# A change to a kernel

A Trainium2 kernel in raw Bass. Each change is traced through the code before it is run; then its result is given, and at the end why.

## The inputs

The reference program's inputs, by name, type and shape:

~~~text
x: float32 [8, 96, 64, 64]
L0_conv_in_proj_w: float32 [384, 96]
L0_conv_conv_w: float32 [192, 1, 4]
L0_conv_conv_b: float32 [192]
L0_conv_x_proj_w: float32 [38, 192]
L0_conv_dt_proj_w: float32 [192, 6]
L0_conv_dt_proj_b: float32 [192]
L0_conv_A_log: float32 [192, 16]
L0_conv_D: float32 [192]
L0_conv_out_proj_w: float32 [96, 192]
L0_conv_ln_gamma: float32 [96]
L0_conv_ln_beta: float32 [96]
L1_attn_Wqkv: float32 [96, 288]
L1_attn_bqkv: float32 [288]
L1_attn_Wff: float32 [96, 96]
L1_attn_bff: float32 [96]
L1_ffn_W1: float32 [384, 96]
L1_ffn_b1: float32 [384]
L1_ffn_W2: float32 [96, 384]
L1_ffn_b2: float32 [96]
~~~

## The kernel

This version passes the check below. Parts that the changes do not touch are left out, as marked.

~~~python
import numpy as np
import concourse.bass as bass
from concourse import mybir
from contextlib import ExitStack
B, C, L = 8, 96, 4096
INNER, STATE, TAPS, RANK = 192, 16, 4, 6
HEADS, HIDDEN = 6, 384
T = 512
CH = L // T
HALO = TAPS - 1
S = T + 1
LOW = 128
HIGH = INNER - LOW
NSUB = 4
QUADS = 6
QUAD = 4
BLOCKS = QUADS * QUAD
LEAD = 2
ROW = C * L // 128
GT = ROW // CH
FIRST = 3
ZS = 3
XS = 3
LINEAR = 40.0
H = T // 2
W2 = T + H
SPIN = 256
AHEAD = 2
# ... lines 29 to 34 stand in the diff
NDA = 2
FEED_PE = [("apply", 0), ("up1", 4), ("down", 5), ("var", 2), ("up0", 3), ("up2", 3), ("cen", 1)]
FEED_ACT = [("hc1", 4), ("yc", 5), ("ln", 2), ("rs", 2), ("hc0", 3), ("sq", 1), ("hc2", 3)]
FEED_DVE = [("q8", 3), ("x2", 0), ("hb0", 4), ("hb2", 4), ("hb1", 4), ("h8", 4), ("yb", 5)]
OVER = 1
def build(nc, I, cols, out):
    f32, f16 = mybir.dt.float32, mybir.dt.float16
    fp8 = mybir.dt.float8e5
    ALU = mybir.AluOpType
# ... lines 44 to 46 left out
    with ctx:
# ... lines 48 to 51 left out
        def sem(name):
            return ctx.enter_context(nc.semaphore(name))
        LAST = B * CH - 1
# ... lines 55 to 65 left out
        def place(k):
            return (k if known(k) else k.c) % CH
        def there(k):
            return not known(k) or 0 <= k <= LAST
        def early(k):
            return not known(k) or 0 <= k <= LAST - CH
        def leading(k):
            return 0 < k < CH + 1
        def inside(k):
# ... lines 75 to 80 stand in the diff
            return k * per + more if known(k) else k.first[per] + (k.c * per + more)
        def kept(k):
            return count(k, 16, 16 * (CH + 2) + 16)
        class Progress:
            def __init__(self, name, per=1, exists=there):
                self.sem, self.per, self.exists = sem(name), per, exists
            def at(self, k, n=None):
                return count(k, self.per, LEAD * self.per + (self.per if n is None else n))
        class ByBatch(Progress):
            def at(self, k, n=None):
                return batch(k) * self.per + (LEAD * self.per + (self.per if n is None else n))
        class Ahead(Progress):
            def at(self, k):
                return count(k, 1, LEAD + 1 - FIRST * CH)
        R = sb("R", [128, QUADS, QUAD, S])
        flat = R[:, :, :, :].rearrange("p s q t -> p (s q t)")
        gx = [flat[:, n * ROW:(n + 1) * ROW].rearrange("p (k t) -> p k t", t=T) for n in range(FIRST)]
        stage = flat[:, FIRST * ROW:QUADS * QUAD * S]
# ... lines 99 to 113 left out
        wz, cb, dsk, wx, one_row, dtw = (W[n] for n in ("wz_in", "conv_b", "D", "wx", "one_row", "dtw"))
# ... lines 115 to 142 left out
        Bs = sb("Bs", [128, 2, 2, T])
# ... lines 144 to 147 left out
        us = sb("us", [128, QUADS, T])
        D = sb("D", [128, NDBU, QUAD, T + 1])[:, :, :, 0:T]
        bc_d = nc.dram_tensor("bc_d", (2, 2, STATE, T), f32).ap()
        lo_d = nc.dram_tensor("lo_d", (2, 2, 32, QUAD, T), f32).ap()
# ... lines 152 to 176 left out
        Y, PB, G0, G1, G2, G3 = bank("Y"), bank("PB"), bank("G0"), bank("G1"), bank("G2"), bank("G3")
# ... lines 178 to 180 left out
        gx_in = [sem("gx_in0"), sem("gx_in1"), sem("gx_in2"), sem("gx_in3")]
        g_stats = sem("g_stats")
        s_in = sem("s_in")
        passed = sem("passed")
        x_in, xq_in = sem("x_in"), sem("xq_in")
        bc_out, sp_out = sem("bc_out"), [sem("dl_out"), sem("du_out")]
        b_in = [sem("b_in0"), sem("b_in1")]
        c_in = [sem("c_in0"), sem("c_in1")]
# ... lines 189 to 194 stand in the diff
        x1_in, th_in = sem("x1_in"), sem("th_in")
        late_x, late_t = sem("late_x"), sem("late_t")
        normed = Progress("normed")
        gset = ByBatch("gset")
        gn_mean, gn_dev = Ahead("gn_mean"), Ahead("gn_dev")
        gn_aggr, gn_mm, gn_act = ByBatch("gn_aggr"), ByBatch("gn_mm", 2), ByBatch("gn_act", 6, later)
        front_mm = Progress("front_mm", 4)
        front_ev = Progress("front_ev", 4)
        silued = Progress("silued", 2)
        back_mm = Progress("back_mm", 3)
        st_done = Progress("st_done")
        sp_done = Progress("sp_done", 3)
        dl_done, du_done = Progress("dl_done"), Progress("du_done")
        exp_done = Progress("exp_done", BLOCKS)
        b_put = Progress("b_put", 3)
        dbu_d, dbu_p = Progress("dbu_d", 3), Progress("dbu_p", 3)
        scanned = Progress("scanned", BLOCKS)
        hc_done = Progress("hc_done", QUADS)
        summed = Progress("summed", QUADS)
        skipped = Progress("skipped")
        gated = Progress("gated", 2)
        post_mm = Progress("post_mm", 6)
        post_act = Progress("post_act", 5)
        post_ln = Progress("post_ln", 2)
        post_dve = Progress("post_dve", 4)
        fold_mm, fold_ev = ByBatch("fold_mm", 4), ByBatch("fold_ev", 4, early)
        f_apply, last_tokens = sem("f_apply"), sem("last_tokens")
        f_x2, f_cen, f_sq, f_var = (Progress(n, 1, inside) for n in ("f_x2", "f_cen", "f_sq", "f_var"))
        f_ln, f_rs, f_q8 = (Progress(n, 1, inside) for n in ("f_ln", "f_rs", "f_q8"))
        f_up, f_h16, f_hb, f_h8 = (
            Progress("f_up", 3, inside), Progress("f_h16", 3, inside), Progress("f_hb", 3, inside),
            Progress("f_h8", 1, inside))
        f_down, f_y16, f_yb, f_out = (Progress(n, 1, inside) for n in ("f_down", "f_y16", "f_yb", "f_out"))
        by_act = [normed, gset, gn_mean, gn_dev, gn_act, front_ev, silued, st_done, sp_done, b_put, exp_done, post_act,
                  post_ln, f_sq, f_ln, f_rs, f_h16, f_hb, f_h8, f_y16, f_yb]
        by_dve = [gn_aggr, dl_done, dbu_d, scanned, gated, post_dve, f_q8, f_out, fold_ev]
        by_pe = [gn_mm, front_mm, back_mm, summed, skipped, post_mm, fold_mm, f_x2, f_cen, f_var, f_up, f_down]
        by_pool = [du_done, dbu_p, hc_done]
        def credit(eng, sems):
            for s in sems:
                eng.sem_inc(s.sem, LEAD * s.per)
        block = ctx.enter_context(nc.Block())
        def own_wait(eng):
            eng.sem_inc(passed, 1)
        EXP_LN, SILU = "natural_log_exp_and_others", "silu_and_others"
        PERS = (1, 2, 3, 4, 5, 6, 16, BLOCKS, 32)
        def iterations(eng, iteration, begin=-AHEAD, end=LAST + 1 + ON):
            for g in range(begin, end):
                iteration(g)
        def freed(progress, k, n=None):
            if not progress.exists(k):
# ... lines 246 to 251 stand in the diff
            for s in range(len(ks) + max(lag for _, lag in order)):
                for name, lag in order:
                    if 0 <= s - lag < len(ks):
                        steps[name](ks[s - lag])
        LEFT = list(range(LAST + 1 - CH - OVER, LAST + 1))
        LATE_CEN, LATE_VAR, LATE_UP, LATE_APPLY, LATE_DOWN = (G0, G1), G2, (DA[0], DA[1], Y), PB, G3
        def x1_of(m):
            if known(m) and m == LAST:
                return x1[:, :]
            return xt[:, m % XS, :] if early(m) else tx[:, place(m), :]
        def tokens_of(m):
            if known(m) and m == LAST:
# ... lines 264 to 269 left out
        def low(buf, s):
            return buf[:, 0:QUAD, :]
        def high(buf):
            return buf[:, QUAD:QUADS, :].unsqueeze(1).to_broadcast([128, 2, 2, T])
        def shaped(quad, s):
            return quad if s in LOWS else quad.rearrange("p (w i) t -> p w i t", i=2)
        def of_states(buf, s):
            if s in LOWS:
                h, w = LOWS[s]
                return buf[:, h, w, :].unsqueeze(1).to_broadcast([128, QUAD, T])
            return buf[:, HIGHS[s], :, :].unsqueeze(2).to_broadcast([128, 2, 2, T])
# ... lines 281 to 283 left out
        def _(sp_eng):
# ... lines 285 to 307 left out
            def load_stats(k):
                sp_eng.wait_ge(gn_dev.sem, gn_dev.at(k - 1))
# ... lines 310 to 312 left out
            def keep_x1(k):
                if not known(k) or k < LAST:
                    sp_eng.wait_ge(post_dve.sem, post_dve.at(k, 2))
# ... lines 316 to 318 left out
            def keep_th(k):
                if not known(k) or k < LAST:
                    sp_eng.wait_ge(post_dve.sem, post_dve.at(k, 3))
# ... lines 322 to 324 left out
            def spill_bc(k):
                sp_eng.wait_ge(st_done.sem, st_done.at(k))
                if there(k - 2):
                    for n in range(2):
                        sp_eng.wait_ge(b_in[n], count(k - 2, 16, 16))
                        sp_eng.wait_ge(c_in[n], count(k - 2, 16, 16))
# ... lines 331 to 336 left out
            def spill(k, w):
                done, src, spread_in = ((dl_done, dl, d_in), (du_done, du, u_in))[w]
                p = place(k) % 2
                sp_eng.wait_ge(done.sem, done.at(k))
                if there(k - 2):
                    for n in range(2):
                        sp_eng.wait_ge(spread_in[n], count(k - 2, 16, 16))
                sp_eng.dma_start(lo_d[p, w].rearrange("e i t -> (e i) t"), src[:, part(0)]).then_inc(sp_out[w], 16)
                spill_high(p, w, src)
            def first_spills():
# ... lines 347 to 349 left out
                for w, done, src in ((0, dl_done, dl), (1, du_done, du)):
                    sp_eng.wait_ge(done.sem, done.at(0))
                    sp_eng.sem_inc(sp_out[w], 16)
                    spill_high(0, w, src)
            def copies(src, n):
                return src.rearrange("e i t -> e (i t)").unsqueeze(1).to_broadcast([32, NSUB, n * T])
            def spread(k, w, n, dst, landed):
# ... lines 357 to 359 left out
                else:
                    sp_eng.wait_ge(sp_out[w], count(k, 48, 48))
                if n == 0:
                    sp_eng.dma_start(dst[:, 0:QUAD, :], copies(lo_d[p, w], QUAD)).then_inc(landed[0], 16)
                else:
                    sp_eng.dma_start(dst[:, QUAD:QUADS, :], copies(hi_d[p, w], 2)).then_inc(landed[1], 16)
            def spread_delta(k, n):
                sp_eng.wait_ge(exp_done.sem, exp_done.at(k - 1, (4, 6)[n] * QUAD))
                spread(k, 0, n, ds, d_in)
            def spread_du(k, n):
                if n == 0:
                    sp_eng.wait_ge(dbu_d.sem, dbu_d.at(k - 1))
                sp_eng.wait_ge(dbu_p.sem, dbu_p.at(k - 1, 1 + 2 * n))
                spread(k, 1, n, us, u_in)
# ... lines 374 to 376 left out
            def load_b(k, n):
                sp_eng.wait_ge(bc_out, count(k, 16, 16))
                sp_eng.wait_ge(dbu_d.sem, dbu_d.at(k - 1, 2 + n))
                sp_eng.wait_ge(dbu_p.sem, dbu_p.at(k - 1, 2 + n))
                sp_eng.dma_start(Bs[:, n, :, :].rearrange("p w t -> p (w t)"),
                                 states(place(k) % 2, 0, n)).then_inc(b_in[n], 16)
            def load_c(k, n):
                sp_eng.wait_ge(bc_out, count(k, 16, 16))
# ... lines 385 to 400 left out
            def store(m):
                sp_eng.wait_ge(f_out.sem, f_out.at(m))
# ... lines 403 to 405 left out
            def load_late():
                sp_eng.wait_ge(summed.sem, summed.at(LAST))
                sp_eng.wait_ge(x1_out, kept(LAST - 1))
                sp_eng.wait_ge(th_out, kept(LAST - 1))
# ... lines 410 to 413 left out
            def iteration(g):
# ... lines 415 to 461 left out
                if known(g) and g == LAST + 1:
                    load_late()
            iterations(sp_eng, iteration)
            for m in LEFT[OVER:]:
                sp_eng.wait_ge(f_out.sem, f_out.at(m))
                t = place(m) * T
                sp_eng.dma_start(out[batch(m), :, t:t + T], x1_of(m)).then_inc(o_out, 16)
            sp_eng.wait_ge(o_out, kept(LAST))
        @block.gpsimd
        def _(pool):
            credit(nc.gpsimd, by_pool)
            def first_delta_u():
                pool.wait_ge(dl_low, 1)
                pool.wait_ge(silued.sem, silued.at(0, 1))
                nc.gpsimd.tensor_tensor(du[:, part(0)], dl[:, part(0)], u[:, 0, part(0)], ALU.mult).then_inc(du_low, 1)
                pool.wait_ge(dl_done.sem, dl_done.at(0))
                nc.gpsimd.tensor_tensor(du[:, part(1)], dl[:, part(1)], u[:, 0, part(1)], ALU.mult).then_inc(du_done.sem, 1)
            def delta_u(k):
# ... lines 480 to 482 left out
                    pool.wait_ge(low_out[1], 16)
                pool.wait_ge(dl_done.sem, dl_done.at(k))
                pool.wait_ge(silued.sem, silued.at(k, 1))
                if there(k - 1):
                    pool.wait_ge(sp_out[1], count(k - 1, 48, 48))
                nc.gpsimd.tensor_tensor(du[:, :], dl[:, :], u[:, place(k) % 2, :], ALU.mult)\
                    .then_inc(du_done.sem, 1)
            def inputs(k, s, done=dbu_p.sem):
# ... lines 491 to 496 stand in the diff
                pool.wait_ge(scanned.sem, scanned.at(k, QUAD * (s + 1)))
                pool.wait_ge(c_in[pair(s)], count(k, 16, 16))
                nc.gpsimd.tensor_tensor(shaped(R[:, s, :, 0:T], s), shaped(R[:, s, :, 1:S], s), of_states(Cs, s),
                                        ALU.mult).then_inc(hc_done.sem, 1)
            def iteration(g):
                if there(g - 1):
                    product(g - 1, 5)
                if there(g):
# ... lines 505 to 518 left out
            def late_result(m):
                pool.wait_ge(f_yb.sem, f_yb.at(m))
                pool.wait_ge(f_x2.sem, f_x2.at(m))
                nc.gpsimd.tensor_tensor(x1_of(m), y16[:, :], x1_of(m), ALU.add).then_inc(f_out.sem, 1)
# ... lines 523 to 525 left out
        def _(act):
            credit(nc.scalar, by_act)
# ... lines 528 to 534 left out
            def chunk_mean(k):
                act.wait_ge(s_in, count(k, 16, 16 - 16 * FIRST * CH))
                if place(k) == 0:
                    act.wait_ge(gn_aggr.sem, gn_aggr.at(k - CH))
                i, j = place(k) // 2, 3 * (place(k) % 2)
                nc.scalar.activation(xg[:, :], xg[:, :], ACT.Identity, scale=1.0 / GT,
                                     accum_out=bsa[:, i, j + 1:j + 2]).then_inc(gn_mean.sem, 1)
            def chunk_dev(k):
                act.wait_ge(gn_mean.sem, gn_mean.at(k))
                i, j = place(k) // 2, 3 * (place(k) % 2)
                nc.scalar.activation(xg[:, :], xg[:, :], ACT.Square, scale=-1.0 * GT, bias=bsa[:, i, j + 1:j + 2],
                                     accum_out=bsa[:, i, j + 2:j + 3]).then_inc(gn_dev.sem, 1)
            def group_square(k, src, n):
                if n == 1:
                    act.wait_ge(gn_mm.sem, gn_mm.at(k, 1))
                    nc.scalar.activation(gt[:, 0:1], src[:, 0:1], ACT.Square).then_inc(gn_act.sem, 1)
                else:
                    act.wait_ge(gn_act.sem, gn_act.at(k, 1))
                    nc.scalar.activation(gt[:, 1:2], gt[:, 0:1], ACT.Identity,
                                         bias=mv[:, batch(k) % FIRST, 1:2]).then_inc(gn_act.sem, 1)
                    nc.scalar.activation(gt[0:C, 2:3], src[0:C, 1:2], ACT.Identity,
                                         scale=-1.0).then_inc(gn_act.sem, 1)
            def group_scale(k, src, n):
                if n == 1:
                    act.wait_ge(gn_mm.sem, gn_mm.at(k, 2))
                    nc.scalar.activation(gt[0:C, 3:4], src[0:C, 0:1], ACT.Ln,
                                         bias=epsn[0:C, :]).then_inc(gn_act.sem, 1)
                elif n == 2:
                    act.wait_ge(gn_act.sem, gn_act.at(k, 4))
                    nc.scalar.activation(gsc[:, :], gt[0:C, 3:4], ACT.Exp, scale=-0.5).then_inc(gn_act.sem, 1)
                else:
                    act.wait_ge(gn_act.sem, gn_act.at(k, 5))
                    nc.scalar.activation(gsh[:, :], gt[0:C, 2:3], ACT.Identity,
                                         scale=gsc[:, :]).then_inc(gn_act.sem, 1)
            for n in range(1, 3):
                group_square(0, G0, n)
            for n in range(1, 4):
                group_scale(0, G1, n)
            def set_batch(k):
                act.wait_ge(gn_act.sem, gn_act.at(k))
                nc.scalar.copy(cgs[:, 0:1], gsc[:, :])
                nc.scalar.copy(cgs[:, 1:2], gsh[:, :]).then_inc(gset.sem, 1)
                act.wait_ge(gset.sem, gset.at(k))
            def norm(k):
                if place(k) == 0:
                    set_batch(k)
                act.wait_ge(x_in, count(k, 16, 16))
                lo = HALO if place(k) == 0 else 0
                if lo:
                    act.wait_ge(front_mm.sem, front_mm.at(k - 1))
                    nc.scalar.copy(un[:, 0:HALO], zero[0:C, 0:HALO])
                nc.scalar.activation(un[:, lo:], un[:, lo:], ACT.Identity, bias=cgs[:, 1:2],
                                     scale=cgs[:, 0:1]).then_inc(normed.sem, 1)
            def front_evac(k, n, src):
                evac(k, n, src, n + 1)
            def evac(k, n, src, after):
                act.wait_ge(front_mm.sem, front_mm.at(k, after))
                if n == 0:
                    act.wait_ge(silued.sem, silued.at(k - 1, 1 if k == 1 else None))
                if n in (0, 3):
                    v = n // 3
                    nc.scalar.activation(raw[:, 0, part(v)], src[:, 0:T - H * v], ACT.Identity,
                                         bias=cb[:, v:v + 1]).then_inc(front_ev.sem, 1)
                else:
                    v = n - 1
                    nc.scalar.copy(raw[:, 1, part(v)], src[:, 0:T - H * v]).then_inc(front_ev.sem, 1)
            def silu_u(k, after=None):
                act.wait_ge(front_ev.sem, front_ev.at(k, after))
                act.wait_ge(skipped.sem, skipped.at(k - 2))
                act.wait_ge(du_done.sem, du_done.at(k - 2))
                nc.scalar.activation(u[:, place(k) % 2, :], raw[:, 0, :], ACT.Silu).then_inc(silued.sem, 1)
            def silu(k):
                silu_u(k)
                if there(k - ZS):
                    act.wait_ge(gated.sem, gated.at(k - ZS))
                nc.scalar.activation(z[:, k % ZS, :], raw[:, 1, :], ACT.Silu).then_inc(silued.sem, 1)
                nc.scalar.preload_act_table_set(EXP_LN)
            def state_rows(k, src):
                act.wait_ge(back_mm.sem, back_mm.at(k, 1))
                act.wait_ge(back_mm.sem, back_mm.at(k - 1))
                if there(k - 1):
                    act.wait_ge(bc_out, count(k - 1, 16, 16))
                nc.scalar.activation(st[:, :], src[:, :], ACT.Identity, bias=one_row).then_inc(st_done.sem, 1)
            def parts(k, v, src):
                act.wait_ge(back_mm.sem, back_mm.at(k, 2 + v))
                act.wait_ge(du_done.sem, du_done.at(k - 1))
                if there(k - 1):
                    act.wait_ge(sp_out[0], count(k - 1, 48, 48))
                if k == 1:
                    act.wait_ge(low_out[0], 16)
                nc.scalar.activation(dl[:, part(v)], src[:, 0:T - H * v], ACT.Exp).then_inc(sp_done.sem, 1)
            def softplus(k):
                act.wait_ge(sp_done.sem, sp_done.at(k, 2))
                nc.scalar.activation(dl[:, :], dl[:, :], ACT.Ln, bias=1.0).then_inc(sp_done.sem, 1)
            def put_b(k, s):
                if k == 0 and s == 1:
                    return
                h, w = LOWS[s]
# ... lines 633 to 640 stand in the diff
                    act.wait_ge(d_in[0 if s in LOWS else 1], count(k, 16, 16))
                act.wait_ge(scanned.sem, scanned.at(k, j + 1 - NDA))
                i = q if s in LOWS else QUAD + q % 2
                nc.scalar.activation(DA[j % NDA][:, :], ds[:, i, :], ACT.Exp,
                                     scale=A[:, j:j + 1]).then_inc(exp_done.sem, 1)
            def square(k, n, src):
                act.wait_ge(post_mm.sem, post_mm.at(k, 1 + 2 * n))
                act.wait_ge(post_mm.sem, post_mm.at(k, 2) if n else post_mm.at(k - 1, 4))
                nc.scalar.activation(sq[:, :], src[0:C, :], ACT.Square).then_inc(post_act.sem, 1)
            def inv_ln(k, n, src):
                act.wait_ge(post_mm.sem, post_mm.at(k, 2 + 2 * n))
                act.wait_ge(post_dve.sem, post_dve.at(k, 1) if n else post_dve.at(k - 1, 3))
                nc.scalar.activation(rs[:, :], src[0:C, :], ACT.Ln, bias=epsn[0:C, :]).then_inc(post_ln.sem, 1)
            def inv_std(k, n):
                act.wait_ge(post_ln.sem, post_ln.at(k, n + 1))
                nc.scalar.activation(rs[:, :], rs[:, :], ACT.Exp, scale=-0.5).then_inc(post_act.sem, 1)
            def token_copy(k, src):
                act.wait_ge(post_mm.sem, post_mm.at(k, 5))
                act.wait_ge(post_mm.sem, post_mm.at(k - 1, 6))
                nc.scalar.copy(tT[:, :, 0:C], src[:, 0:4 * C].rearrange("p (a c) -> p a c", c=C))\
                    .then_inc(post_act.sem, 1)
# ... lines 662 to 665 left out
            def inv_ln_x2(m, src):
                act.wait_ge(f_var.sem, f_var.at(m))
                act.wait_ge(f_q8.sem, f_q8.at(m - 1))
# ... lines 669 to 672 left out
            def hidden(m, n, src):
                act.wait_ge(f_up.sem, f_up.at(m, n + 1))
                act.wait_ge(f_h8.sem, f_h8.at(m - 1))
                nc.scalar.copy(h16[:, n, :], src[:, :]).then_inc(f_h16.sem, 1)
# ... lines 677 to 684 left out
                nc.scalar.activation(h8[:, :, :], h16[:, :, :], ACT.Relu, saturate=False).then_inc(f_h8.sem, 1)
            def output(m, src):
                act.wait_ge(f_down.sem, f_down.at(m))
                act.wait_ge(f_out.sem, f_out.at(m - 1))
                nc.scalar.copy(y16[:, :], src[0:C, :]).then_inc(f_y16.sem, 1)
            def output_bias(m):
                act.wait_ge(f_y16.sem, f_y16.at(m))
                nc.scalar.activation(y16[:, :], y16[:, :], ACT.Identity, bias=b2q[:, :]).then_inc(f_yb.sem, 1)
# ... lines 693 to 708 stand in the diff
                    group_square(g + 3, PB, 1)
                    group_square(g + 3, PB, 2)
                decay(g, 1, 3)
# ... lines 712 to 719 stand in the diff
                    group_scale(g + 3, PB, 3)
                put_b(g, 3)
                decay(g, 2, 2)
                square(g - 1, 0, G1)
                decay(g, 2, 3)
                norm(g + 2)
                inv_ln(g - 1, 0, G3)
                inv_std(g - 1, 0)
# ... lines 728 to 736 left out
                front_evac(g + 2, 0, G3)
                decay(g, 4, 1)
                front_evac(g + 2, 1, G1)
# ... lines 740 to 742 left out
                front_evac(g + 2, 2, G3)
# ... lines 744 to 750 left out
            def iteration(g):
                if leading(g):
# ... lines 753 to 756 left out
                if there(g + 1) and g > 0:
                    front_evac(g + 1, 3, G1)
# ... lines 759 to 772 left out
                if place(g + 3) == 0 and later(g + 3):
                    group_square(g + 3, PB, 1)
                if there(g):
                    decay(g, 1, 2)
                if place(g + 3) == 0 and later(g + 3):
                    group_square(g + 3, PB, 2)
                if there(g):
                    decay(g, 1, 3)
                if inside(g - 11):
                    output(g - 11, G1)
# ... lines 783 to 791 left out
                if place(g + 3) == 0 and later(g + 3):
                    group_scale(g + 3, PB, 1)
                if there(g):
                    decay(g, 2, 2)
                if there(g - 1):
                    square(g - 1, 0, G1)
# ... lines 798 to 807 left out
                if place(g + 3) == 0 and later(g + 3):
                    group_scale(g + 3, PB, 2)
# ... lines 810 to 813 left out
                if place(g + 3) == 0 and later(g + 3):
                    group_scale(g + 3, PB, 3)
# ... lines 816 to 823 left out
                if there(g + 2):
                    front_evac(g + 2, 0, G3)
# ... lines 826 to 832 left out
                if there(g + 2):
                    front_evac(g + 2, 1, G1)
# ... lines 835 to 838 left out
                if there(g + 2):
                    front_evac(g + 2, 2, G3)
# ... lines 841 to 870 left out
            def ending():
                k, m = LAST, LEFT[0] - 1
# ... lines 873 to 875 left out
                output(m - 1, G1)
# ... lines 877 to 882 left out
                inv_ln(k, 1, G1)
# ... lines 884 to 894 left out
            def beginning():
                nc.scalar.copy(un[:, 0:HALO], zero[0:C, 0:HALO])
                act.wait_ge(x_in, 16)
                act.wait_ge(gn_act.sem, gn_act.at(0))
                nc.scalar.activation(un[:, HALO:], un[:, HALO:], ACT.Identity, bias=gsh[:, :],
                                     scale=gsc[:, :]).then_inc(normed.sem, 1)
                nc.scalar.preload_act_table_set(SILU)
                set_batch(0)
                for v, src in enumerate((G3, G1)):
                    act.wait_ge(front_mm.sem, front_mm.at(0, 1 + v))
                    last = nc.scalar.activation(u[:, 0, part(v)], src[:, 0:T - H * v], ACT.Silu, bias=cb[:, v:v + 1])
                    if v == 0:
                        last.then_inc(front_ev.sem, 2)
                    else:
                        last.then_inc(silued.sem, 1)
# ... lines 910 to 912 left out
                for v in range(2):
                    act.wait_ge(front_mm.sem, front_mm.at(0, 3 + v))
                    nc.scalar.copy(z[:, 0, part(v)], DA[v][:, 0:T - H * v]).then_inc(front_ev.sem, 1)
                norm(1)
                parts(0, 0, G3)
                act.wait_ge(sp_done.sem, sp_done.at(0, 1))
                nc.scalar.activation(dl[:, part(0)], dl[:, part(0)], ACT.Ln, bias=1.0).then_inc(soft_low, 1)
                parts(0, 1, G0)
                act.wait_ge(sp_done.sem, sp_done.at(0, 2))
                nc.scalar.activation(dl[:, part(1)], dl[:, part(1)], ACT.Ln, bias=1.0).then_inc(sp_done.sem, 1)
# ... lines 923 to 926 left out
                act.wait_ge(front_ev.sem, front_ev.at(0))
                nc.scalar.activation(z[:, 0, :], z[:, 0, :], ACT.Silu).then_inc(silued.sem, 1)
                evac(1, 3, G1, 4)
# ... lines 930 to 934 left out
            iterations(act, iteration, 0, LAST + 1)
# ... lines 936 to 941 left out
        def _(dve):
# ... lines 943 to 947 left out
            def stats(n, parts):
                per = ROW // T // len(parts)
                if n:
                    dve.wait_ge(gn_aggr.sem, gn_aggr.at(CH * n - CH))
# ... lines 952 to 957 left out
                nc.vector.bn_aggr(mv[:, n, :], bst[:, :, :]).then_inc(gn_aggr.sem, 1)
# ... lines 959 to 964 left out
            credit(nc.vector, by_dve)
# ... lines 966 to 968 left out
            for t in range(TAPS):
                step(nc.vector.tensor_tensor(wcv[:, t, :], wxm, cwb[:, t, :], ALU.mult))
# ... lines 971 to 973 left out
            for v in range(2):
                step(nc.vector.tensor_scalar(wd[:, v, :], wd[:, v, :], dsk[:, v:v + 1], None, ALU.mult))
            step(nc.vector.tensor_scalar(wom[:, :], wom[:, :], 1.0 / C, None, ALU.mult))
            for v in range(3):
                step(nc.vector.tensor_scalar(wo[:, v, :], wo[:, v, :], wom[:, v:v + 1], None, ALU.subtract))
            step(nc.vector.tensor_scalar(w1q[:, :], w1f, 1.0, None, ALU.mult, saturate=False))
            step(nc.vector.tensor_scalar(w2q[:, :, :], w2f, 1.0, None, ALU.mult, saturate=False))
            step(nc.vector.tensor_scalar(b1h[:, :], b1f, 1.0, None, ALU.mult, saturate=False))
            step(nc.vector.tensor_scalar(b2h[:, :], b2f, 1.0, None, ALU.mult, saturate=False))
# ... lines 983 to 986 left out
            wf = PB[0:C + 1, 0:2 * C].rearrange("p (v c) -> p v c", c=C)
# ... lines 988 to 990 left out
            def aggregate(k):
                if known(k) and k < FIRST * CH:
                    return
                dve.wait_ge(gn_dev.sem, gn_dev.at(k + CH - 1))
                dve.wait_ge(gn_act.sem, gn_act.at(k - CH))
                own_wait(nc.vector)
                nc.vector.bn_aggr(mv[:, batch(k) % FIRST, :], bsa[:, :, :]).then_inc(gn_aggr.sem, 1)
            def inputs(k, s):
                dve.wait_ge(scanned.sem, scanned.at(k, QUAD * (s + 1 - NDBU)))
                if k == 0 and s == 1:
                    return
                dve.wait_ge(b_put.sem, b_put.at(k, BY_DVE[s]))
                dve.wait_ge(u_in[0], count(k, 16, 16))
# ... lines 1004 to 1009 stand in the diff
                if q == 0:
                    if k == 0 and s == 1:
                        dve.wait_ge(first_quad, 1)
                    elif s in BY_DVE:
                        dve.wait_ge(dbu_d.sem, dbu_d.at(k, BY_DVE[s]))
# ... lines 1015 to 1020 stand in the diff
            def delta(k, *src):
                for v in range(2):
                    if v or k:
                        dve.wait_ge(sp_done.sem, sp_done.at(k))
                    else:
                        dve.wait_ge(soft_low, 1)
                    last = nc.vector.scalar_tensor_tensor(out=dl[:, part(v)], in0=dl[:, part(v)],
                                                          scalar=LINEAR, in1=src[v][:, 0:T - H * v], op0=ALU.min, op1=ALU.max)
                    if k == 0 and v == 0:
                        last.then_inc(dl_low, 1)
                last.then_inc(dl_done.sem, 1)
                if known(k) and k == 0:
                    stats(2, gx_in[3:4])
            def gate(k, v):
                dve.wait_ge(summed.sem, summed.at(k, 4 + 2 * v))
                dve.wait_ge(post_mm.sem, post_mm.at(k - 1, 1))
                nc.vector.tensor_tensor(yv[:, part(v)], Y[:, 0:T - H * v], z[:, k % ZS, part(v)], ALU.mult).then_inc(gated.sem, 1)
            def scale_out(k, o):
                dve.wait_ge(post_act.sem, post_act.at(k, 2))
                nc.vector.scalar_tensor_tensor(out=o[0:C, :], in0=o[0:C, :], scalar=gam, in1=rs[:, :],
                                               op0=ALU.mult, op1=ALU.mult).then_inc(post_dve.sem, 1)
            def add_x(k, o):
                dve.wait_ge(post_dve.sem, post_dve.at(k, 1))
                dve.wait_ge(xq_in, count(k, 16, 16))
                nc.vector.scalar_tensor_tensor(out=x1[:, :], in0=o[0:C, :], scalar=bet, in1=xq[:, :],
                                               op0=ALU.add, op1=ALU.add).then_inc(post_dve.sem, 1)
            def token_norm(k, o):
                dve.wait_ge(post_act.sem, post_act.at(k, 4))
# ... lines 1049 to 1051 left out
                nc.vector.tensor_tensor(th[0:C, :], o[0:C, :], rs[:, :], ALU.mult).then_inc(post_dve.sem, 1)
            def gram(k, o):
                dve.wait_ge(post_mm.sem, post_mm.at(k, 6))
                dve.wait_ge(post_dve.sem, post_dve.at(k - 1))
                if place(k) == 0:
                    nc.vector.tensor_copy(G[:, :], o[0:C + 1, 0:C + 1]).then_inc(post_dve.sem, 1)
                else:
                    nc.vector.tensor_tensor(G[:, :], o[0:C + 1, 0:C + 1], G[:, :], ALU.add)\
                        .then_inc(post_dve.sem, 1)
            def fold(k, n, o):
                dve.wait_ge(fold_mm.sem, fold_mm.at(k, n))
                both = o[0:C + 1, 0:2 * C].rearrange("p (v c) -> p v c", c=C)
                if n == 1:
                    nc.vector.tensor_copy(ga[:, :], o[0:C + 1, 0:C]).then_inc(fold_ev.sem, 1)
                elif n == 2:
                    nc.vector.tensor_tensor(gk[:, :], o[0:C, 0:C], mask, ALU.mult).then_inc(fold_ev.sem, 1)
                elif n == 3:
                    nc.vector.tensor_copy(gp[0:C, :, :], both[0:C]).then_inc(fold_ev.sem, 1)
                else:
                    if there(k - CH - 1):
                        dve.wait_ge(f_x2.sem, f_x2.at(k - CH - 1))
                    nc.vector.tensor_copy(MT[:, batch(k) % 2, :, :], both).then_inc(fold_ev.sem, 1)
            def norm_x2(m, o):
# ... lines 1075 to 1077 left out
                nc.vector.tensor_tensor(q8[:, :], o[0:C, :], frs[:, :], ALU.mult, saturate=False).then_inc(f_q8.sem, 1)
            def result(m, o):
                dve.wait_ge(f_x2.sem, f_x2.at(m))
                dve.wait_ge(f_yb.sem, f_yb.at(m))
                nc.vector.tensor_tensor(x1_of(m), o[0:C, :], y16[:, :], ALU.add).then_inc(f_out.sem, 1)
            def iteration(g):
                if place(g + 3) == 0 and later(g + 3):
# ... lines 1085 to 1095 left out
                if place(g - 10) == 0 and early(g - 10):
                    fold(g - 10, 4, G1)
                if there(g):
                    scan(g, 0, 3)
                if inside(g - 12):
                    result(g - 12, G2)
                if there(g - 1):
                    gate(g - 1, 1)
                if there(g):
                    scan(g, 1, 0)
# ... lines 1106 to 1111 stand in the diff
                if there(g):
                    scan(g, 2, 1)
                if there(g + 1):
                    delta(g + 1, G3, G0)
                if there(g):
                    scan(g, 2, 2)
                    inputs(g, 3)
                    scan(g, 2, 3)
                if there(g - 1):
                    scale_out(g - 1, G1)
                if there(g):
                    scan(g, 3, 0)
                if there(g - 1):
                    add_x(g - 1, G1)
# ... lines 1126 to 1151 left out
            def ending():
                k, m = LAST, LEFT[0] - 1
# ... lines 1154 to 1157 left out
                gram(k - 1, PB)
# ... lines 1159 to 1164 left out
                result(m - 1, PB)
                last_copy(DA[1])
                gram(k, G1)
                for n in range(1, 5):
                    fold(LEFT[OVER], n, DA[1])
            def last_copy(src):
                dve.wait_ge(post_mm.sem, post_mm.at(LAST, 5))
                dve.wait_ge(post_mm.sem, post_mm.at(LAST - 1, 6))
                nc.vector.tensor_copy(tT[:, :, 0:C], src[:, 0:4 * C].rearrange("p (a c) -> p a c", c=C))\
                    .then_inc(last_tokens, 1)
            iterations(dve, iteration, end=LAST + 1)
# ... lines 1176 to 1198 left out
        def _(pe):
# ... lines 1200 to 1208 left out
            def group_centre(k, o):
                pe.wait_ge(gn_aggr.sem, gn_aggr.at(k))
# ... lines 1211 to 1213 left out
            def group_var(k, o):
                pe.wait_ge(gn_act.sem, gn_act.at(k, 3))
# ... lines 1216 to 1220 left out
            group_var(0, G1)
            spin(5, Y, *ones)
            pe.wait_ge(gn_act.sem, gn_act.at(0, 4))
            pe.wait_ge(w_conv, 1)
            def conv(k, v, o, taps=range(TAPS)):
                for t in taps:
                    if t == 0:
                        pe.wait_ge(normed.sem, normed.at(k))
# ... lines 1229 to 1243 left out
            def x_proj(k, o):
                pe.wait_ge(silued.sem, silued.at(k, 1))
# ... lines 1246 to 1250 left out
            def dt_proj(k, v, o):
                if k == 0 and v == 0:
                    spin(2, Y, *ones)
                pe.wait_ge(st_done.sem, st_done.at(k))
# ... lines 1255 to 1260 left out
            def sum_states(k, s):
                pe.wait_ge(hc_done.sem, hc_done.at(k, s + 1))
                if s == 0:
                    pe.wait_ge(gated.sem, gated.at(k - 1))
                for q in range(QUAD):
# ... lines 1266 to 1272 left out
            def add_skip(k, v):
                if v:
                    pe.wait_ge(gated.sem, gated.at(k, 1))
# ... lines 1276 to 1281 left out
            def out_proj(k, o):
                pe.wait_ge(gated.sem, gated.at(k))
# ... lines 1284 to 1288 left out
            def variance(k, n, o):
                pe.wait_ge(post_act.sem, post_act.at(k, 3 if n else 1))
                one(o[0:C, :], avg, sq[:, :]).then_inc(post_mm.sem, 1)
            def centre(k, o):
                pe.wait_ge(post_dve.sem, post_dve.at(k, 2))
                one(o[0:C, :], cen, x1[:, :]).then_inc(post_mm.sem, 1)
            def to_tokens(k, o):
                pe.wait_ge(post_dve.sem, post_dve.at(k, 3))
# ... lines 1297 to 1299 left out
            def gram(k, o):
                if k == LAST:
                    pe.wait_ge(last_tokens, 1)
                else:
                    pe.wait_ge(post_act.sem, post_act.at(k, 5))
# ... lines 1305 to 1307 left out
            def fold(k, n, o):
                both = o[0:C + 1, 0:2 * C].rearrange("p (v c) -> p v c", c=C)
                if n == 1:
                    pe.wait_ge(post_dve.sem, post_dve.at(k + CH - 1))
                else:
                    pe.wait_ge(fold_ev.sem, fold_ev.at(k, n - 1))
# ... lines 1314 to 1322 left out
            def landed(m):
# ... lines 1324 to 1326 left out
                elif m < LAST:
# ... lines 1328 to 1330 left out
                else:
                    pe.wait_ge(post_dve.sem, post_dve.at(m, 3))
                    pe.wait_ge(post_mm.sem, post_mm.at(m, 3))
            def centre_x2(m, o):
                if place(m) == 0:
                    pe.wait_ge(fold_ev.sem, fold_ev.at(m))
# ... lines 1337 to 1350 left out
            def up(m, n, o):
                pe.wait_ge(f_q8.sem, f_q8.at(m))
# ... lines 1353 to 1360 left out
            def iteration(g):
# ... lines 1362 to 1366 left out
                if place(g - 10) == 0 and early(g - 10):
                    freed(front_ev, g + 1, 4)
                    fold(g - 10, 4, G1)
                if inside(g - 12):
                    ((place(g - 10) == 0 and freed(fold_ev, g - 10, 3)) or freed(f_h16, g - 11, 3)
                     or freed(post_ln, g - 2, 2) or freed(f_h16, g - 11, 1) or freed(f_q8, g - 11)
                     or freed(post_dve, g - 3, 4) or freed(post_act, g - 3, 5) or freed(f_out, g - 13))
# ... lines 1374 to 1376 left out
                if there(g + 1):
                    (freed(post_dve, g - 2, 3) or (place(g - 10) == 0 and freed(fold_ev, g - 10, 1))
                     or freed(f_ln, g - 11) or freed(dl_done, g))
                    x_proj(g + 1, G0)
                if there(g - 2):
                    (freed(f_out, g - 12) or (place(g - 10) == 0 and freed(fold_ev, g - 10, 3))
                     or freed(f_h16, g - 11, 3) or freed(post_ln, g - 2, 2))
                    to_tokens(g - 2, G2)
                if place(g + 3) == 0 and later(g + 3):
                    pe.wait_ge(dbu_d.sem, dbu_d.at(g, BY_DVE[1]))
                    group_centre(g + 3, PB)
                if there(g + 1):
                    (freed(f_h16, g - 11, 2)
                     or freed(front_ev, g + 1, 3))
                    dt_proj(g + 1, 0, G3)
                if inside(g - 11):
                    ((place(g - 10) == 0 and freed(fold_ev, g - 10, 4)) or freed(front_ev, g + 1, 4)
                     or freed(front_ev, g + 1, 2)
                     or freed(post_dve, g - 2, 2) or freed(f_y16, g - 12))
                    down(g - 11, G1)
                if there(g + 1):
                    freed(st_done, g + 1)
                    dt_proj(g + 1, 1, G0)
                if there(g - 2):
                    freed(post_act, g - 2, 5)
                    gram(g - 2, G2)
                if place(g + 3) == 0 and later(g + 3):
                    group_var(g + 3, PB)
                if there(g - 1):
                    (freed(f_y16, g - 11) or (place(g - 10) == 0 and freed(fold_ev, g - 10, 4))
                     or freed(front_ev, g + 1, 4))
                    out_proj(g - 1, G1)
                if inside(g - 10):
                    freed(post_dve, g - 2, 4)
                    centre_x2(g - 10, G2)
                if there(g - 1):
                    (freed(dl_done, g + 1)
                     or freed(f_h16, g - 11, 2))
                    variance(g - 1, 0, G3)
                if inside(g - 10):
                    freed(dl_done, g + 1) or freed(st_done, g + 1) or freed(post_dve, g - 2, 3)
                    variance_x2(g - 10, G0)
                if there(g + 2):
                    freed(post_ln, g - 1, 1) or freed(dl_done, g + 1)
                    conv(g + 2, 0, G3)
                if place(g - 9) == 0 and early(g - 9):
                    freed(f_ln, g - 10) or freed(dl_done, g + 1)
# ... lines 1424 to 1426 left out
                if there(g + 2):
                    (freed(post_dve, g - 1, 2) or freed(f_y16, g - 11)
                     or (place(g - 10) == 0 and freed(fold_ev, g - 10, 4)) or freed(front_ev, g + 1, 4))
                    z_proj(g + 2, 0, G1)
                if place(g - 9) == 0 and early(g - 9):
                    freed(front_ev, g + 2, 1)
                    fold(g - 9, 2, G3)
                if there(g - 1):
                    ((place(g - 9) == 0 and freed(fold_ev, g - 9, 1)) or freed(f_ln, g - 10)
                     or freed(dl_done, g + 1))
                    centre(g - 1, G0)
                if there(g + 2):
                    (place(g - 9) == 0 and freed(fold_ev, g - 9, 2)) or freed(front_ev, g + 2, 1)
                    z_proj(g + 2, 1, G3)
                if inside(g - 10):
                    freed(f_q8, g - 10)
# ... lines 1443 to 1445 left out
                if inside(g - 10):
                    (freed(front_ev, g + 2, 3) or (place(g - 9) == 0 and freed(fold_ev, g - 9, 2))
                     or freed(front_ev, g + 2, 1) or freed(post_ln, g - 1, 1) or freed(dl_done, g + 1)
                     or freed(f_h16, g - 11, 2))
                    up(g - 10, 1, G3)
                if there(g - 1):
                    freed(f_h16, g - 10, 1) or freed(f_q8, g - 10) or freed(post_dve, g - 2, 4)
                    variance(g - 1, 1, G2)
                if there(g + 2):
                    freed(front_ev, g + 2, 2)
                    conv(g + 2, 1, G1, (0, 1))
# ... lines 1457 to 1467 left out
                if there(g + 2):
                    conv(g + 2, 1, G1, (2, 3))
            def ending():
                k, m = LAST, LEFT[0] - 1
# ... lines 1472 to 1477 left out
                gram(k - 1, PB)
                out_proj(k, DA[0])
                pe.wait_ge(post_dve.sem, post_dve.at(k - 1, 2))
                down(m - 1, G1)
                pe.wait_ge(f_h16.sem, f_h16.at(m - 1, 2))
                variance(k, 0, G3)
                pe.wait_ge(f_out.sem, f_out.at(m - 2))
                centre_x2(m, G2)
                pe.wait_ge(post_dve.sem, post_dve.at(k - 1))
                x2_tokens(m - 1, PB)
                centre(k, DA[1])
                pe.wait_ge(post_act.sem, post_act.at(k - 1, 5))
                variance_x2(m, G0)
                pe.wait_ge(f_y16.sem, f_y16.at(m - 1))
                variance(k, 1, G1)
                x2_x1(m - 1, PB)
# ... lines 1494 to 1501 left out
                gram(k, G1)
                x2_x1(m, Y)
                for n in range(1, 5):
                    fold(LEFT[OVER], n, DA[1])
                    if n < 4:
                        spin(1, G1, *weights)
                down(m, G3)
            def beginning():
                conv(0, 0, G3)
                conv(0, 1, G1)
# ... lines 1512 to 1515 left out
                pe.wait_ge(front_ev.sem, front_ev.at(0, 1))
                dt_proj(0, 0, G3)
                dt_proj(0, 1, G0)
                one(PB[0:C + 1, 0:2 * C].rearrange("p (v c) -> p v c", c=C), wfT, idcen).then_inc(w_fold, 1)
                conv(1, 0, G2)
                pe.wait_ge(front_ev.sem, front_ev.at(0))
                z_proj(1, 0, DA[0])
                z_proj(1, 1, DA[1])
                conv(1, 1, G1)
            beginning()
            iterations(pe, iteration, 0, LAST + 1)
# ... lines 1527 to 1533 left out
            def late_centre(m):
                pe.wait_ge(f_x2.sem, f_x2.at(m))
                pe.wait_ge(f_q8.sem, f_q8.at(m - 2))
# ... lines 1537 to 1546 left out
            pe.wait_ge(fold_ev.sem, fold_ev.at(LAST))
# ... lines 1548 to 1550 left out
def kernel(x, L0_conv_in_proj_w, L0_conv_conv_w, L0_conv_conv_b, L0_conv_x_proj_w, L0_conv_dt_proj_w,
# ... lines 1552 to 1567 left out
    for s in range(QUADS):
        for q in range(QUAD):
# ... lines 1570 to 1607 left out
    kept = {
        "off_group": consts["off_group"], "of_group": consts["of_group"], "A_log": np.asarray(L0_conv_A_log)[chans, states],
        "conv_b": cols_of(np.asarray(L0_conv_conv_b)[chan], 2), "wz_in": win[:, INNER + ychan],
        "wx": wx, "one_row": consts["one_row"], "dtw": dtw, "D": cols_of(np.asarray(L0_conv_D)[chan], 2),
# ... lines 1612 to 1624 left out
    def side_by_side(tensors):
        width = sum(int(np.prod(np.shape(a)[1:])) for a in tensors.values())
        whole, where, at = np.zeros((128, width), np.float32), {}, 0
# ... lines 1628 to 1648 left out
~~~

## The check

Each version is built for the chip and then run in the instruction-level simulator with its race detector on. The run must end, and the outputs must be finite and agree with the reference within bounds. A version can fail by a data race, a semaphore race, a deadlock, NaN or inf, wrong values, a read of memory that it has not written, or a refusal by the build. The simulator fills memory that was never written with NaN and refuses most reads of bytes that still belong to an earlier tile.

## Change 1, to the kernel above

~~~diff
--- before.py
+++ after.py
@@ -29,6 +29,7 @@
 ON = 5
 LOWS = {0: (0, 0), 1: (0, 1), 2: (1, 0), 3: (1, 1)}
 HIGHS = {4: 0, 5: 1}
+SHARE = 64
 BY_DVE = {0: 1, 1: 2, 3: 3}
 BY_POOL = {2: 1, 4: 2, 5: 3}
 NDBU = 3
@@ -75,6 +76,8 @@
             return 0 <= k <= LAST - CH - OVER
         def later(k):
             return not known(k) or CH <= k <= LAST
+        def shares(k):
+            return leading(k) and not (place(k + 3) == 0 and later(k + 3))
         def ahead(k):
             return not known(k) or FIRST * CH <= k <= LAST
         def count(k, per, more=0):
@@ -189,6 +192,7 @@
         d_in = [sem("d_in0"), sem("d_in1")]
         u_in = [sem("u_in0"), sem("u_in1")]
         first_quad = sem("first_quad")
+        end_b, end_d = sem("end_b"), sem("end_d")
         soft_low, dl_low, du_low = sem("soft_low"), sem("dl_low"), sem("du_low")
         low_out = [sem("dl_low_out"), sem("du_low_out")]
         o_out, x1_out, th_out = sem("o_out"), sem("x1_out"), sem("th_out")
@@ -246,6 +250,8 @@
                 return False
             nc.tensor.wait_ge(progress.sem, progress.at(k, n))
             return True
+        def ends(k):
+            return sum(shares(j) for j in range(k + 1))
         def steps_to(k, s):
             return 2 if known(k) and k == 0 and s == 3 else 1
         def skewed(ks, steps, order):
@@ -491,6 +497,10 @@
                 pool.wait_ge(scanned.sem, scanned.at(k, QUAD * (s + 1 - NDBU)))
                 pool.wait_ge(b_in[pair(s)], count(k, 16, 16))
                 pool.wait_ge(u_in[0 if s in LOWS else 1], count(k, 16, 16))
+                if s == 2 and shares(k):
+                    nc.gpsimd.tensor_tensor(D[:, 2, :, 0:T - SHARE], us[:, 0:QUAD, 0:T - SHARE],
+                                            Bs[:, 1, 0, 0:T - SHARE].unsqueeze(1).to_broadcast([128, QUAD, T - SHARE]), ALU.mult).then_inc(done, 1)
+                    return
                 nc.gpsimd.tensor_tensor(shaped(D[:, s % NDBU, :, :], s), low(us, s) if s in LOWS else high(us),
                                         of_states(Bs, s), ALU.mult).then_inc(done, 1)
             def product(k, s):
@@ -633,8 +643,14 @@
                 if s == 3 and place(k + 3) == 0 and later(k + 3):
                     act.wait_ge(gn_act.sem, gn_act.at(k + 3, 4))
                 act.wait_ge(b_in[h], count(k, 16, 16))
+                if s == 3 and shares(k):
+                    act.wait_ge(end_d, ends(k))
                 act.wait_ge(dbu_d.sem, dbu_d.at(k, BY_DVE[s] - steps_to(k, s)))
                 nc.scalar.copy(PB[:, :], Bs[:, h, w, :]).then_inc(b_put.sem, steps_to(k, s))
+            def put_end_b(k):
+                act.wait_ge(b_in[1], count(k, 16, 16))
+                act.wait_ge(dbu_d.sem, dbu_d.at(k, BY_DVE[1] - (1 if k == 0 else 0)))
+                nc.scalar.copy(PB[:, T - SHARE:], Bs[:, 1, 0, T - SHARE:]).then_inc(end_b, 1)
             def decay(k, s, q):
                 j = QUAD * s + q
                 if q == 0:
@@ -693,16 +709,18 @@
             def leading_iteration(g):
                 put_b(g, 1)
                 decay(g, 0, 1)
-                front_evac(g + 1, 3, G1)
                 if there(g - 2):
                     inv_std(g - 2, 1)
                 decay(g, 0, 2)
+                front_evac(g + 1, 3, G1)
                 decay(g, 0, 3)
                 silu(g + 1)
                 decay(g, 1, 0)
                 decay(g, 1, 1)
+                decay(g, 1, 2)
+                if shares(g):
+                    put_end_b(g)
                 state_rows(g + 1, G0)
-                decay(g, 1, 2)
                 if there(g - 2):
                     token_copy(g - 2, G2)
                 if place(g + 3) == 0 and later(g + 3):
@@ -712,8 +730,8 @@
                 parts(g + 1, 0, G3)
                 decay(g, 2, 0)
                 parts(g + 1, 1, G0)
+                decay(g, 2, 1)
                 softplus(g + 1)
-                decay(g, 2, 1)
                 if place(g + 3) == 0 and later(g + 3):
                     group_scale(g + 3, PB, 1)
                     group_scale(g + 3, PB, 2)
@@ -1004,6 +1022,12 @@
                 nc.vector.tensor_tensor(D[:, s % NDBU, :, :], low(us, s),
                                         PB[:, :].unsqueeze(1).to_broadcast([128, QUAD, T]), ALU.mult)\
                     .then_inc(dbu_d.sem, steps_to(k, s))
+            def last_inputs(k):
+                dve.wait_ge(scanned.sem, scanned.at(k - 1))
+                dve.wait_ge(end_b, ends(k))
+                dve.wait_ge(u_in[0], count(k, 16, 16))
+                nc.vector.tensor_tensor(D[:, 2, :, T - SHARE:], us[:, 0:QUAD, T - SHARE:],
+                                        PB[:, T - SHARE:].unsqueeze(1).to_broadcast([128, QUAD, SHARE]), ALU.mult).then_inc(end_d, 1)
             def scan(k, s, q):
                 j = QUAD * s + q
                 dve.wait_ge(exp_done.sem, exp_done.at(k, j + 1))
@@ -1015,6 +1039,8 @@
                     else:
                         dve.wait_ge(dbu_p.sem, dbu_p.at(k, BY_POOL[s]))
                     dve.wait_ge(summed.sem, summed.at(k - 1, s + 1))
+                if s == 2 and q == 0 and shares(k):
+                    dve.wait_ge(end_d, ends(k))
                 before = 0.0 if place(k) == 0 else R[:, s, q, T:S]
                 nc.vector.tensor_tensor_scan(R[:, s, q, 1:S], DA[j % NDA][:, :], D[:, s % NDBU, q, :], before,
                                              ALU.mult, ALU.add).then_inc(scanned.sem, 1)
@@ -1106,6 +1132,8 @@
                     scan(g, 1, 1)
                     scan(g, 1, 2)
                     scan(g, 1, 3)
+                    if shares(g):
+                        last_inputs(g)
                     scan(g, 2, 0)
                 if there(g - 2):
                     gram(g - 2, G2)
~~~

### Trace

1. The hunks, in order.
- `SHARE = 64`: a column count.
- `shares(k)`: a predicate over chunk numbers.
- Semaphores `end_b` and `end_d`, without credit.
- `ends(k)`: the count of sharing chunks up to k.
- Pool `inputs`, s == 2: writes `D[:, 2, :, 0:448]` from `us` and `Bs[:, 1, 0]`.
- ACT `put_b`, s == 3: an added wait on `end_d`. New `put_end_b` writes columns 448..511 of PSUM bank PB.
- `leading_iteration`: `front_evac(g+1, 3)` goes after `decay(g, 0, 2)`, `decay(g, 1, 2)` before `state_rows`, `put_end_b` between those two, and `decay(g, 2, 1)` before `softplus`.
- DVE `last_inputs` writes `D[:, 2, :, 448:]` from `us` and PB.
- `scan(k, 2, 0)`: an added wait on `end_d`.
- DVE iteration: `last_inputs(g)` between `scan(g, 1, 3)` and `scan(g, 2, 0)`.

2. Which chunks share? `leading(k)` holds for k = 1..8. `place(k + 3) == 0 and later(k + 3)` removes k = 5, since 8 % 8 is 0 and 8 is later. The set is 1, 2, 3, 4, 6, 7, 8. `ends` gives 1, 2, 3, 4 for k = 1..4, then 5, 6, 7 for k = 6..8. Chunk 0 is excluded, so its special `steps_to` path is untouched. ACT emits `put_end_b` only in `leading_iteration`, which belongs to `if leading(g)`, the same range. Each chunk gets one increment of `end_b` and one of `end_d`, and every wait is guarded by `shares`.

3. Does the split compute the same product? `LOWS[2]` is (1, 0), so the old operand was `Bs[:, 1, 0, :]` broadcast over QUAD. Pool covers columns 0..447 with it. `put_end_b` copies `Bs[:, 1, 0, T - SHARE:]` into the same PB columns, and `last_inputs` multiplies them by `us[:, 0:QUAD, T - SHARE:]`. Slot 2 % 3 = 2 is right. The view of D ends at T, so the open slice has 64 columns. Values and shapes agree.

4. Legality. Pool touches only D, us and Bs, all SBUF. `last_inputs` has one PSUM input and one SBUF input, within the one-PSUM-input limit that the Trainium skill's PSUM page gives for VectorE. ACT writes PB by the same form of copy as the existing `put_b`; 64 columns stay inside the bank. The PB dtype is declared in omitted lines, but no new dtype appears.

5. Can two engines meet in PB? Take k = 1. `put_b(1, 1)` signals `b_put`, then DVE `inputs(1, 1)` reads PB and raises `dbu_d` to 2 for the chunk. `put_end_b` waits `dbu_d.at(k, BY_DVE[1] - 0)`, that 2, so the reader is finished. `last_inputs` waits `end_b` >= 1 before it reads. `put_b(1, 3)` waits `end_d` >= 1 before it overwrites. DVE `inputs(1, 3)` waits `b_put` 3. The next chunk's `put_b(·, 0)` waits the full `dbu_d`. The group-norm matmuls into PB are issued in iteration 5, exactly the one excluded. `gram(k-1, PB)` belongs to the ending. All accesses to the bank are chained.

6. Can slot 2 of D be overwritten or read too early? Its previous holder is s = 5 of k-1. Pool waits `scanned.at(k, 0)` and `last_inputs` waits `scanned.at(k - 1)`, both meaning all 24 scans of k-1. The two writers use disjoint columns. `scan(k, 2, 0)` waits `dbu_p.at(k, 1)` and `end_d`. Scans 2,1 to 2,3 follow on DVE; the VectorE page warns that queue order does not make a same-engine read-after-write safe, but the sequencer passed the `end_d` wait only after `last_inputs` completed, and that covers the later scans too. Pool's s = 5 write waits `scanned.at(k, 12)`, after all the readers.

7. Are the sources held long enough? `spread_du(k+1, 0)` waits `dbu_d.at(k)`, the completion of `inputs(k, 3)`. That needed `b_put` 3, from a `put_b` that waited `end_d`; so `last_inputs` has finished with us. `load_b(k+1, 1)` waits `dbu_d.at(k, 3)`, which by the same chain follows `end_b`, so the new ACT read of Bs is over. The first reads wait `b_in[1]` and `u_in[0]` at 16-step full counts.

8. Can the semaphore counts be confused? `end_b` is raised by ACT alone, `end_d` by DVE alone. Increment n+1 of `end_b` requires `dbu_d` 2 of the next sharing chunk, after `last_inputs` of the former one passed its wait. Increment n+1 of `end_d` needs that `end_b`, which ACT issues after its wait in `put_b(k, 3)`. No wait can be met by another chunk's step.

9. Deadlock through `put_end_b` and the later `state_rows`? ACT now holds `state_rows(g+1)` behind `decay(g, 1, 2)`, j = 6, which waits for 5 scans, so `scan(g, 1, 0)` must run. DVE has `gate(g-1, 1)` before it, needing `summed.at(g-1, 6)`. Could PE be stuck at `dt_proj(g+1, 0)`, which waits `st_done`? From `x_proj` to `out_proj(g-1)` every PE line is printed and none sums states, while `out_proj` waits the full `gated(g-1)`. The sums therefore stand before `x_proj`, ahead of `dt_proj`. `x_proj` needs `silued(g+1, 1)`, which ACT still issues before `decay(g, 1, 0)`. `dbu_d` 2 is already implied by `scan(g, 1, 0)`. This closes.

10. `put_end_b` also waits `b_in[1]` before `state_rows(g+1)`. `load_b(g, 1)` depends on `bc_out` of g and on chunk g-1 only. If SP issued `spill_bc(g+1)` before it, a cycle would form; the SP iteration order is in omitted lines. No printed line puts the spill first.

11. The moved pieces. `front_evac(g+1, 3)` now follows `decay(g, 0, 2)`, which waits for `scan(g, 0, 0)`; that scan needs `summed.at(g-1, 1)`, `dbu_d` 1 and the first decay, none of them from chunk g+1. `inv_std(g-2, 1)` is merely earlier, behind its own `post_ln` wait. `silu(g+1)` still follows the evacuation and waits `front_ev`. `decay(g, 2, 1)`, j = 9, waits 8 scans, all before `delta(g+1)` on DVE, which is what needs `softplus`. DA reuse remains guarded by `scanned.at(k, j + 1 - NDA)`.

12. Does the added `end_d` wait close a loop? `put_b(g, 3)` needs `last_inputs`, which sits after `scan(g, 1, 3)`, whose decay precedes it on ACT; `end_b` is also raised earlier on ACT. DVE reaches `delta(g+1)` later, with `softplus` already issued before `put_b(g, 3)`. No loop.

13. Weighing. The riskiest new access is the read of PB by `last_inputs` between two ACT writes of that bank; `act.wait_ge(end_d, ends(k))` before the s = 3 copy closes it, and that wait also carries the protection of us and Bs. What remains is the unseen SP order of step 10. The forecast is a pass.

Verdict before the run: it passes the check (chance of passing: 86 in 100).

### Result

The version passed the check.

## Why change 1 passed

A near version deadlocked:

~~~text
DeadlockException: Deadlock detected!
simulate(): machine quiescent with 5 timeline(s) still parked — deadlock:
  Core 0: DVE waits for ACT, ACT waits for DVE.
  Core 0: DVE is stuck at I-16528 (EventSemaphore, just before kernel.py:1032): end_b (Sem130) is 3 and must be >= 4. ACT I-7050 (TensorCopy, kernel.py:656) would add 1, but comes 54 instructions after I-6959, where ACT is stuck; 5 more instructions would add to it.
  Core 0: ACT is stuck at I-6959 (EventSemaphore, just before kernel.py:652): end_d (Sem131) is 2 and must be >= 4. DVE I-16529 (TensorTensor, kernel.py:1032) would add 1, but comes 1 instruction after I-16528, where DVE is stuck; 6 more instructions would add to it.
[cut]
~~~

From that version to this one:

~~~diff
--- before.py
+++ after.py
@@ -193,5 +193,5 @@
         u_in = [sem("u_in0"), sem("u_in1")]
         first_quad = sem("first_quad")
-        end_b, end_d = Progress("end_b"), Progress("end_d")
+        end_b, end_d = sem("end_b"), sem("end_d")
         soft_low, dl_low, du_low = sem("soft_low"), sem("dl_low"), sem("du_low")
         low_out = [sem("dl_low_out"), sem("du_low_out")]
@@ -230,7 +230,7 @@
             Progress("f_h8", 1, inside))
         f_down, f_y16, f_yb, f_out = (Progress(n, 1, inside) for n in ("f_down", "f_y16", "f_yb", "f_out"))
-        by_act = [end_b, normed, gset, gn_mean, gn_dev, gn_act, front_ev, silued, st_done, sp_done, b_put, exp_done, post_act,
+        by_act = [normed, gset, gn_mean, gn_dev, gn_act, front_ev, silued, st_done, sp_done, b_put, exp_done, post_act,
                   post_ln, f_sq, f_ln, f_rs, f_h16, f_hb, f_h8, f_y16, f_yb]
-        by_dve = [end_d, gn_aggr, dl_done, dbu_d, scanned, gated, post_dve, f_q8, f_out, fold_ev]
+        by_dve = [gn_aggr, dl_done, dbu_d, scanned, gated, post_dve, f_q8, f_out, fold_ev]
         by_pe = [gn_mm, front_mm, back_mm, summed, skipped, post_mm, fold_mm, f_x2, f_cen, f_var, f_up, f_down]
         by_pool = [du_done, dbu_p, hc_done]
@@ -251,9 +251,6 @@
             nc.tensor.wait_ge(progress.sem, progress.at(k, n))
             return True
-        def seen(k):
-            n = 1
-            while k + n <= LAST and not shares(k + n):
-                n += 1
-            return n
+        def ends(k):
+            return sum(shares(j) for j in range(k + 1))
         def steps_to(k, s):
             return 2 if known(k) and k == 0 and s == 3 else 1
@@ -648,5 +645,5 @@
                 act.wait_ge(b_in[h], count(k, 16, 16))
                 if s == 3 and shares(k):
-                    act.wait_ge(end_d.sem, end_d.at(k))
+                    act.wait_ge(end_d, ends(k))
                 act.wait_ge(dbu_d.sem, dbu_d.at(k, BY_DVE[s] - steps_to(k, s)))
                 nc.scalar.copy(PB[:, :], Bs[:, h, w, :]).then_inc(b_put.sem, steps_to(k, s))
@@ -654,5 +651,5 @@
                 act.wait_ge(b_in[1], count(k, 16, 16))
                 act.wait_ge(dbu_d.sem, dbu_d.at(k, BY_DVE[1] - (1 if k == 0 else 0)))
-                nc.scalar.copy(PB[:, T - SHARE:], Bs[:, 1, 0, T - SHARE:]).then_inc(end_b.sem, seen(k))
+                nc.scalar.copy(PB[:, T - SHARE:], Bs[:, 1, 0, T - SHARE:]).then_inc(end_b, 1)
             def decay(k, s, q):
                 j = QUAD * s + q
@@ -1028,8 +1025,8 @@
             def last_inputs(k):
                 dve.wait_ge(scanned.sem, scanned.at(k - 1))
-                dve.wait_ge(end_b.sem, end_b.at(k))
+                dve.wait_ge(end_b, ends(k))
                 dve.wait_ge(u_in[0], count(k, 16, 16))
                 nc.vector.tensor_tensor(D[:, 2, :, T - SHARE:], us[:, 0:QUAD, T - SHARE:],
-                                        PB[:, T - SHARE:].unsqueeze(1).to_broadcast([128, QUAD, SHARE]), ALU.mult).then_inc(end_d.sem, seen(k))
+                                        PB[:, T - SHARE:].unsqueeze(1).to_broadcast([128, QUAD, SHARE]), ALU.mult).then_inc(end_d, 1)
             def scan(k, s, q):
                 j = QUAD * s + q
@@ -1044,5 +1041,5 @@
                     dve.wait_ge(summed.sem, summed.at(k - 1, s + 1))
                 if s == 2 and q == 0 and shares(k):
-                    dve.wait_ge(end_d.sem, end_d.at(k))
+                    dve.wait_ge(end_d, ends(k))
                 before = 0.0 if place(k) == 0 else R[:, s, q, T:S]
                 nc.vector.tensor_tensor_scan(R[:, s, q, 1:S], DA[j % NDA][:, :], D[:, s % NDBU, q, :], before,
~~~

The easiest place to break was the counting of `end_b` and `end_d`. Only chunks 1, 2, 3, 4, 6, 7 and 8 share, so a count tied to the chunk number does not match the increments. `ends(k)` sums `shares(j)` up to k. Chunk 1 therefore waits for 1, and plain semaphores start without credit; `put_end_b` and `last_inputs` each add 1.

The near version used `Progress`. There `at(k)` is k + LEAD + 1, which is 4 for chunk 1. The credit in `by_act` and `by_dve` gives 2, and `seen(1)` adds 1 because chunk 2 shares. The total is 3, since `seen` pads for unshared chunks after a sharing one and nothing paid for chunk 0 before the first.

The message agrees. DVE is stuck with `end_b` at 3 needing 4, in `last_inputs` of chunk 1, with I-7050 (chunk 2) and 5 more still to come. `end_d` is still at its credit of 2, and ACT at I-6959 needs 4, in `put_b(1, 3)`. I-16529, which would raise `end_d`, stands behind I-16528, and 6 more follow it, making the 7 sharing chunks. I-7050 stands behind I-6959, so each waits for the other. The rule comes from the code and the message: an absolute wait needs every earlier step to have been paid.

On a chip. No chip run of this version is shown, and a pass in the simulator leaves that open.

The trace in hindsight. The forecast was right. Steps 1 and 2 decided it: step 1 noted that the semaphores carry no credit, and step 2 derived 1, 2, 3, 4 and then 5, 6, 7 from `ends`, with one increment per sharing chunk; in the near version the waits and the increments did not match in this way. Steps 8 and 12 completed it by showing that no wait can be met by another chunk's step and that `put_b(g, 3)` closes no loop. Step 10 rested on the left-out SP order; the pass settles that doubt, since a cycle there would have stopped the run. Step 4 left the dtype of PB to omitted lines; the build accepted the operands. Step 9 placed the state sums by inference from printed lines, and the completed run is consistent with it.

To carry over. When a semaphore is raised only in some iterations, total its starting credit and increments at the first participating iteration, including skipped ones before it, and compare with the absolute wait. Repeat this across each later gap.
